# Expert phase: the sync queue's path for unused slot groups and the Pool queue's closing copy

A Trainium2 kernel in raw Bass, reviewed for correctness before it was run.

## The reference

~~~python
import numpy as np
import jax
import jax.numpy as jnp
def _softmax(x, axis=-1):
    return jax.nn.softmax(x, axis=axis)
def _gelu(x):
    return jax.nn.gelu(x, approximate=True)
def _silu(x):
    return jax.nn.silu(x)
def _sigmoid(x):
    return jax.nn.sigmoid(x)
def _layernorm(x, axis=-1, eps=1e-05):
    m = jnp.mean(x, axis=axis, keepdims=True)
    v = jnp.var(x, axis=axis, keepdims=True)
    return (x - m) / jnp.sqrt(v + eps)
def _scatter_add(tgt, idx, src, axis=0):
    return tgt.at[idx].add(src)
def _segment_sum(src, seg, n):
    return jax.ops.segment_sum(src, seg, n)
kernel_name = 'mk_adaln_d1_jaxref_r4_43455f'
def setup_inputs(seed: int=0):
    np.random.seed(seed)
    _w = jnp.asarray
    def _L0_attn_setup():
        import jax, jax.numpy as jnp
        import numpy as np
        HID = 512
        D_SSM = 1024
        G = 1
        S = 128
        H = 64
        P = D_SSM // H
        K = 4
        EPS = 1e-05
        CONV_DIM = D_SSM + 2 * G * S
        PROJ = 2 * D_SSM + 2 * G * S + H
        MULT = [0.25, 0.5, 0.75, 1.0, 1.25]
        def _mup_vector():
            v = np.ones(PROJ, np.float32)
            gs = G * S
            v[:D_SSM] *= MULT[0]
            v[D_SSM:2 * D_SSM] *= MULT[1]
            v[2 * D_SSM:2 * D_SSM + gs] *= MULT[2]
            v[2 * D_SSM + gs:2 * D_SSM + 2 * gs] *= MULT[3]
            v[2 * D_SSM + 2 * gs:] *= MULT[4]
            return jnp.asarray(v)
        def _reference_tuple_inner(hidden_states, residual, W_in, conv_w, conv_b, A_log, D, dt_bias, norm_w, W_out, mup_vector):
            B, L, _ = hidden_states.shape
            Hg = H // G
            proj = hidden_states @ W_in * mup_vector
            z, xBC, dt = jnp.split(proj, [D_SSM, D_SSM + CONV_DIM], axis=-1)
            xp = jnp.pad(xBC, ((0, 0), (K - 1, 0), (0, 0)))
            conv = conv_b + sum((conv_w[:, k] * xp[:, k:k + L] for k in range(K)))
            xBC = jax.nn.silu(conv)
            x = xBC[..., :D_SSM].reshape(B, L, G, Hg, P)
            Bm = xBC[..., D_SSM:D_SSM + G * S].reshape(B, L, G, S)
            Cm = xBC[..., D_SSM + G * S:].reshape(B, L, G, S)
            dt = jax.nn.softplus(dt + dt_bias).reshape(B, L, G, Hg)
            dA = jnp.exp(dt * (-jnp.exp(A_log)).reshape(G, Hg))
            xs = (x.transpose(1, 0, 2, 3, 4), Bm.transpose(1, 0, 2, 3), Cm.transpose(1, 0, 2, 3), dA.transpose(1, 0, 2, 3), dt.transpose(1, 0, 2, 3))
            def step(state, inp):
                x_t, B_t, C_t, dA_t, dt_t = inp
                state = state * dA_t[..., None, None] + (dt_t[..., None] * x_t)[..., None] * B_t[:, :, None, None, :]
                y_t = jnp.einsum('bghps,bgs->bghp', state, C_t)
                return (state, y_t)
            state0 = jnp.zeros((B, G, Hg, P, S), hidden_states.dtype)
            _, ys = jax.lax.scan(step, state0, xs)
            y = ys.transpose(1, 0, 2, 3, 4) + D.reshape(G, Hg)[..., None] * x
            y = y.reshape(B, L, D_SSM)
            g = y * jax.nn.silu(z)
            g = g * jax.lax.rsqrt(jnp.mean(jnp.square(g), axis=-1, keepdims=True) + EPS) * norm_w
            out = g @ W_out
            return (out, residual)
        key = jax.random.key(seed)
        ks = jax.random.split(key, 10)
        B, L = (2, 512)
        return {'hidden_states': jax.random.normal(ks[0], (B, L, HID), jnp.float32), 'residual': jax.random.normal(ks[1], (B, L, HID), jnp.float32), 'W_in': jax.random.normal(ks[2], (HID, PROJ), jnp.float32) * 0.02, 'conv_w': jax.random.normal(ks[3], (CONV_DIM, K), jnp.float32) * 0.2, 'conv_b': jax.random.normal(ks[4], (CONV_DIM,), jnp.float32) * 0.02, 'A_log': jax.random.uniform(ks[5], (H,), jnp.float32, 0.0, 1.0), 'D': jax.random.normal(ks[6], (H,), jnp.float32) * 0.5, 'dt_bias': jax.random.normal(ks[7], (H,), jnp.float32) * 0.5, 'norm_w': jnp.ones((D_SSM,), jnp.float32), 'W_out': jax.random.normal(ks[8], (D_SSM, HID), jnp.float32) * 0.02, 'mup_vector': _mup_vector()}
    _L0_attn_in = _L0_attn_setup()
    def _L0_ffn_setup():
        import jax, jax.numpy as jnp
        import numpy as np
        SWIGLU_ALPHA = 1.702
        SWIGLU_LIMIT = 7.0
        B, S, H, E, K, I = (2, 512, 512, 32, 4, 256)
        key = jax.random.key(seed)
        ks = jax.random.split(key, 8)
        return {'hidden_states': jax.random.normal(ks[0], (B, S, H), jnp.float32), 'gate_w': jax.random.normal(ks[1], (E, H), jnp.float32) * 0.02, 'gate_b': jnp.zeros((E,), jnp.float32), 'w_gate': jax.random.normal(ks[2], (E, H, I), jnp.float32) * 0.02, 'b_gate': jnp.zeros((E, I), jnp.float32), 'w_up': jax.random.normal(ks[3], (E, H, I), jnp.float32) * 0.02, 'b_up': jnp.zeros((E, I), jnp.float32), 'w_down': jax.random.normal(ks[4], (E, I, H), jnp.float32) * 0.02, 'b_down': jnp.zeros((E, H), jnp.float32)}
    _L0_ffn_in = _L0_ffn_setup()
    _L0_c = _w((lambda *s: np.random.randn(*s).astype(np.float32) * 0.05)(4, 512))
    _L0_wmod = _w((lambda *s: np.random.randn(*s).astype(np.float32) * 0.05)(512, 6 * 512) * 512 ** (-0.5))
    _d = {'L0_attn_hidden_states': _L0_attn_in['hidden_states'], 'L0_attn_residual': _L0_attn_in['residual'], 'L0_attn_W_in': _L0_attn_in['W_in'], 'L0_attn_conv_w': _L0_attn_in['conv_w'], 'L0_attn_conv_b': _L0_attn_in['conv_b'], 'L0_attn_A_log': _L0_attn_in['A_log'], 'L0_attn_D': _L0_attn_in['D'], 'L0_attn_dt_bias': _L0_attn_in['dt_bias'], 'L0_attn_norm_w': _L0_attn_in['norm_w'], 'L0_attn_W_out': _L0_attn_in['W_out'], 'L0_attn_mup_vector': _L0_attn_in['mup_vector'], 'L0_ffn_gate_w': _L0_ffn_in['gate_w'], 'L0_ffn_gate_b': _L0_ffn_in['gate_b'], 'L0_ffn_w_gate': _L0_ffn_in['w_gate'], 'L0_ffn_b_gate': _L0_ffn_in['b_gate'], 'L0_ffn_w_up': _L0_ffn_in['w_up'], 'L0_ffn_b_up': _L0_ffn_in['b_up'], 'L0_ffn_w_down': _L0_ffn_in['w_down'], 'L0_ffn_b_down': _L0_ffn_in['b_down'], 'L0_c': _L0_c, 'L0_wmod': _L0_wmod}
    _x0 = _d['L0_attn_hidden_states']
    _d['L0_attn_hidden_states'] = jax.random.normal(jax.random.fold_in(jax.random.key(seed), 1), (4, 512, 512), dtype=_x0.dtype)
    del _x0
    return _d
def reference(L0_attn_hidden_states, L0_attn_residual, L0_attn_W_in, L0_attn_conv_w, L0_attn_conv_b, L0_attn_A_log, L0_attn_D, L0_attn_dt_bias, L0_attn_norm_w, L0_attn_W_out, L0_attn_mup_vector, L0_ffn_gate_w, L0_ffn_gate_b, L0_ffn_w_gate, L0_ffn_b_gate, L0_ffn_w_up, L0_ffn_b_up, L0_ffn_w_down, L0_ffn_b_down, L0_c, L0_wmod):
    def _L0_attn_ref(hidden_states, residual, W_in, conv_w, conv_b, A_log, D, dt_bias, norm_w, W_out, mup_vector):
        import jax, jax.numpy as jnp
        import numpy as np
        HID = 512
        D_SSM = 1024
        G = 1
        S = 128
        H = 64
        P = D_SSM // H
        K = 4
        EPS = 1e-05
        CONV_DIM = D_SSM + 2 * G * S
        PROJ = 2 * D_SSM + 2 * G * S + H
        MULT = [0.25, 0.5, 0.75, 1.0, 1.25]
        def _mup_vector():
            v = np.ones(PROJ, np.float32)
            gs = G * S
            v[:D_SSM] *= MULT[0]
            v[D_SSM:2 * D_SSM] *= MULT[1]
            v[2 * D_SSM:2 * D_SSM + gs] *= MULT[2]
            v[2 * D_SSM + gs:2 * D_SSM + 2 * gs] *= MULT[3]
            v[2 * D_SSM + 2 * gs:] *= MULT[4]
            return jnp.asarray(v)
        def _reference_tuple_inner(hidden_states, residual, W_in, conv_w, conv_b, A_log, D, dt_bias, norm_w, W_out, mup_vector):
            B, L, _ = hidden_states.shape
            Hg = H // G
            proj = hidden_states @ W_in * mup_vector
            z, xBC, dt = jnp.split(proj, [D_SSM, D_SSM + CONV_DIM], axis=-1)
            xp = jnp.pad(xBC, ((0, 0), (K - 1, 0), (0, 0)))
            conv = conv_b + sum((conv_w[:, k] * xp[:, k:k + L] for k in range(K)))
            xBC = jax.nn.silu(conv)
            x = xBC[..., :D_SSM].reshape(B, L, G, Hg, P)
            Bm = xBC[..., D_SSM:D_SSM + G * S].reshape(B, L, G, S)
            Cm = xBC[..., D_SSM + G * S:].reshape(B, L, G, S)
            dt = jax.nn.softplus(dt + dt_bias).reshape(B, L, G, Hg)
            dA = jnp.exp(dt * (-jnp.exp(A_log)).reshape(G, Hg))
            xs = (x.transpose(1, 0, 2, 3, 4), Bm.transpose(1, 0, 2, 3), Cm.transpose(1, 0, 2, 3), dA.transpose(1, 0, 2, 3), dt.transpose(1, 0, 2, 3))
            def step(state, inp):
                x_t, B_t, C_t, dA_t, dt_t = inp
                state = state * dA_t[..., None, None] + (dt_t[..., None] * x_t)[..., None] * B_t[:, :, None, None, :]
                y_t = jnp.einsum('bghps,bgs->bghp', state, C_t)
                return (state, y_t)
            state0 = jnp.zeros((B, G, Hg, P, S), hidden_states.dtype)
            _, ys = jax.lax.scan(step, state0, xs)
            y = ys.transpose(1, 0, 2, 3, 4) + D.reshape(G, Hg)[..., None] * x
            y = y.reshape(B, L, D_SSM)
            g = y * jax.nn.silu(z)
            g = g * jax.lax.rsqrt(jnp.mean(jnp.square(g), axis=-1, keepdims=True) + EPS) * norm_w
            out = g @ W_out
            return (out, residual)
        return _reference_tuple_inner(hidden_states, residual, W_in, conv_w, conv_b, A_log, D, dt_bias, norm_w, W_out, mup_vector)[0]
    def _L0_ffn_ref(hidden_states, gate_w, gate_b, w_gate, b_gate, w_up, b_up, w_down, b_down):
        import jax, jax.numpy as jnp
        import numpy as np
        SWIGLU_ALPHA = 1.702
        SWIGLU_LIMIT = 7.0
        B, S, H, E, K, I = (2, 512, 512, 32, 4, 256)
        Bb, Ss, Hh = hidden_states.shape
        x = hidden_states.reshape(-1, Hh)
        logits = x @ gate_w.T + gate_b
        topk_logits, topk_idx = jax.lax.top_k(logits, K)
        topk_weight = jax.nn.softmax(topk_logits.astype(jnp.float32), axis=-1)
        flat_idx = topk_idx.reshape(-1)
        xs = jnp.repeat(x, K, axis=0)
        order = jnp.argsort(flat_idx)
        xt = xs[order]
        gid = flat_idx[order]
        group_sizes = jnp.bincount(flat_idx, length=E).astype(jnp.int32)
        gate = jax.lax.ragged_dot(xt, w_gate, group_sizes) + b_gate[gid]
        up = jax.lax.ragged_dot(xt, w_up, group_sizes) + b_up[gid]
        gate = jnp.minimum(gate, SWIGLU_LIMIT)
        up = jnp.clip(up, -SWIGLU_LIMIT, SWIGLU_LIMIT)
        glu = gate * jax.nn.sigmoid(SWIGLU_ALPHA * gate)
        activated = (up + 1.0) * glu
        outs = jax.lax.ragged_dot(activated, w_down, group_sizes) + b_down[gid]
        inv = jnp.argsort(order)
        outs = outs[inv].reshape(-1, K, Hh)
        y = jnp.sum(outs * topk_weight[..., None], axis=1).astype(x.dtype)
        return y.reshape(Bb, Ss, Hh)
    x = L0_attn_hidden_states
    mod = (_silu(L0_c) @ L0_wmod).reshape(L0_c.shape[0], 6, 1, -1)
    sa, ca, ga, sb, cb, gb = (mod[:, 0], mod[:, 1], mod[:, 2], mod[:, 3], mod[:, 4], mod[:, 5])
    ga = (2 * (ga >= 0) - 1) * jnp.maximum(jnp.abs(ga), 0.25)
    gb = (2 * (gb >= 0) - 1) * jnp.maximum(jnp.abs(gb), 0.25)
    h = _layernorm(x, axis=-1) * (1 + ca) + sa
    x = x + ga * _L0_attn_ref(h, L0_attn_residual, L0_attn_W_in, L0_attn_conv_w, L0_attn_conv_b, L0_attn_A_log, L0_attn_D, L0_attn_dt_bias, L0_attn_norm_w, L0_attn_W_out, L0_attn_mup_vector)
    h = _layernorm(x, axis=-1) * (1 + cb) + sb
    x = x + gb * _L0_ffn_ref(h, L0_ffn_gate_w, L0_ffn_gate_b, L0_ffn_w_gate, L0_ffn_b_gate, L0_ffn_w_up, L0_ffn_b_up, L0_ffn_w_down, L0_ffn_b_down)
    return x
_drawn_inputs = setup_inputs
def setup_inputs(seed=0):
    import zlib
    import numpy as np
    out = dict(_drawn_inputs(seed))
    spreads = {'L0_attn_norm_w': (1.0, 0.6),
     'L0_ffn_gate_b': (0.0, 0.8),
     'L0_ffn_b_gate': (0.0, 0.8),
     'L0_ffn_b_up': (0.0, 0.8),
     'L0_ffn_b_down': (0.0, 0.623)}
    factors = {'L0_attn_conv_b': 3.924,
     'L0_attn_A_log': 8.0,
     'L0_attn_dt_bias': 8.0,
     'L0_ffn_gate_w': 3.45,
     'L0_ffn_w_gate': 4.982,
     'L0_ffn_w_up': 8.0,
     'L0_ffn_w_down': 4.654}
    for name, (base, spread) in spreads.items():
        noise = np.random.default_rng([zlib.crc32(name.encode()), seed]).standard_normal(out[name].shape)
        drawn = base * np.exp(spread * noise) if base else spread * noise
        out[name] = jnp.asarray(drawn.astype(out[name].dtype))
    for name, factor in factors.items():
        out[name] = (out[name] * factor).astype(out[name].dtype)
    return out
~~~

## The kernel before

This version passed the check below.

Parts that the change does not touch are left out, as marked.

~~~python
from contextlib import ExitStack
import numpy as np
import concourse.bass as bass
from concourse import mybir
F32 = mybir.dt.float32
BF16 = mybir.dt.bfloat16
I32 = mybir.dt.int32
U32 = mybir.dt.uint32
ALU = mybir.AluOpType
ACT = mybir.ActivationFunctionType
AX = mybir.AxisListType
P = 128
BATCH, SEQ, HID = 4, 512, 512
KH = HID // P
DI = 1024
HEADS, HD = 64, 16
STATE = 128
TAPS = 4
CONV = DI + 2 * STATE
NCH = CONV // P
PROJ = 2 * DI + 2 * STATE + HEADS
NQ = SEQ // P
NT = BATCH * NQ
EXP, TOPK, FF = 32, 4, 256
SLOTS = 96
RING = 4
AHEAD = RING - 1
WEXP = KH * 2 * FF + 2 * HID
EPS = 1e-5
GRP = 8
NG = HEADS // GRP
DEC = 3 + 12
ROWS = DEC + P // 2
FAR = -32768.0
LOWEST = -88.0
CH = [8, 9, 0, 1, 2, 3, 4, 5, 6, 7]
TURNED = [0] + list(range(2, NCH))
# ... lines 38 to 75 left out
def build(nc, ins, out):
    x, cT, wmod, w_in, w_out, convp, vecs, mup, nw, dcol, gwT, wexp, bexp = ins
    order_a, place, stage_a = plan_banks()
    mod_d = nc.dram_tensor("mod_d", [BATCH, 6 * HID], F32, kind="Internal").ap()
    cum_d = nc.dram_tensor("cum_d", [HEADS, 3, SEQ], BF16, kind="Internal").ap()
    x2_d = nc.dram_tensor("x2_d", [NT * P, HID], F32, kind="Internal").ap()
    h2_d = nc.dram_tensor("h2_d", [NT * P, HID], F32, kind="Internal").ap()
    with ExitStack() as whole:
        def sb(name, shape, dt=F32, ctx=whole):
            return ctx.enter_context(nc.sbuf_tensor(name, shape, dt))
        def sem(name):
            return whole.enter_context(nc.semaphore(name))
        bank = [whole.enter_context(nc.psum_tensor(f"bank{i}", [P, 512], F32)) for i in range(8)]
# ... lines 89 to 93 left out
        mixer(nc, place, order_a, stage_a, x, cT, wmod, w_in, w_out, convp, vecs, mup, nw, dcol, gwT,
              mod_d, cum_d, x2_d, h2_d, bank, ident, upto, ones, top_v, top_i)
        experts(nc, wexp, bexp, mod_d, x2_d, h2_d, out, bank, ident, upto, ones, top_v, top_i)
def mixer(nc, place, order_a, stage_a, x, cT, wmod, w_in, w_out, convp, vecs, mup, nw, dcol, gwT,
          mod_d, cum_d, x2_d, h2_d, bank, ident, upto, ones, top_v, top_i):
    with ExitStack() as ctx:
        def sb(name, shape, dt=F32):
            return ctx.enter_context(nc.sbuf_tensor(name, shape, dt))
        def sem(name):
            return ctx.enter_context(nc.semaphore(name))
# ... lines 104 to 117 left out
        BT = sb("BT", [P, SEQ])
        CT = sb("CT", [P, SEQ])
# ... lines 120 to 149 left out
        M = [pre[:, :, :].rearrange("p a t -> p (a t)")[:, i * GRP * P:(i + 1) * GRP * P] for i in range(2)]
# ... lines 151 to 174 left out
        with ExitStack() as setup:
          one_of_4 = setup.enter_context(nc.sbuf_tensor("one_of_4", [ROWS, 4, P], BF16))
          two_of_t = setup.enter_context(nc.sbuf_tensor("two_of_t", [ROWS, 4, P], BF16))
# ... lines 178 to 299 left out
        S = {n: sem(n) for n in names}
# ... lines 301 to 820 left out
def experts(nc, wexp, bexp, mod_d, x2_d, h2_d, out, bank, ident, upto, ones, top_v, top_i):
    TK = NT * TOPK
    COLS = SLOTS + 4
    perm_d = nc.dram_tensor("perm_d", [P * SLOTS, 1], I32, kind="Internal").ap()
    ys_d = nc.dram_tensor("ys_d", [SLOTS * P, HID], F32, kind="Internal").ap()
    with ExitStack() as ctx:
        def sb(name, shape, dt=F32, c=ctx):
            return c.enter_context(nc.sbuf_tensor(name, shape, dt))
        def sem(name):
            return ctx.enter_context(nc.semaphore(name))
        idx = sb("idx", [P, COLS], I32)
        tab_e = sb("tab_e", [1, COLS], I32)
        tab_n = sb("tab_n", [1, COLS], I32)
        tab_r = sb("tab_r", [1, COLS + 1], I32)
        tab_u = sb("tab_u", [1, SLOTS // 4], I32)
        dest = sb("dest", [P, TK], I32)
        wts = sb("wts", [P, TK])
        with ExitStack() as rt:
            def tb(name, shape, dt=F32):
                return sb(name, shape, dt, rt)
            iota_e = tb("iota_e", [P, EXP])
            iota_s = tb("iota_s", [P, COLS])
            tok = tb("tok", [P, NT], I32)
            zero = tb("zero", [P, SLOTS], I32)
            topf = tb("topf", [P, TK])
            hot = tb("hot", [P, TK, EXP])
            chosen = tb("chosen", [P, NT, EXP])
            acc = tb("acc", [P, NT + 1, EXP])
            cnt_i = tb("cnt_i", [P, EXP], I32)
            ntf = tb("ntf", [P, EXP])
            cin = tb("cin", [P, EXP])
            base = tb("base", [P, EXP])
            pos = tb("pos", [P, NT, EXP])
            destf = tb("destf", [P, TK])
            desti = tb("desti", [P, TK], I32)
            hi_i = tb("hi_i", [P, TK], I32)
            addr = tb("addr", [P, TK], I32)
            cmp = tb("cmp", [P, COLS, EXP])
            used = tb("used", [1, SLOTS // 4])
            before = tb("before", [P, P])
            eid = tb("eid", [P, COLS])
            new = tb("new", [P, COLS])
            cnew = tb("cnew", [P, COLS])
            ev = tb("ev", [P, TK])
            ws = tb("ws", [P, NT])
            r_const = sem("r_const")
            r_step = sem("r_step")
            r_chosen = sem("r_chosen")
            r_pos = sem("r_pos")
            r_addr = sem("r_addr")
            r_zero = sem("r_zero")
            r_ev = sem("r_ev")
            r_exp = sem("r_exp")
            r_scat = sem("r_scat")
            r_idx = sem("r_idx")
            with nc.Block() as block:
                @block.gpsimd
                def _(pool):
                    nc.gpsimd.iota(iota_e[:, :], pattern=[[1, EXP]], base=0, channel_multiplier=0,
                                   allow_small_or_imprecise_dtypes=True).then_inc(r_const, 1)
                    nc.gpsimd.iota(iota_s[:, :], pattern=[[1, COLS]], base=0, channel_multiplier=0,
                                   allow_small_or_imprecise_dtypes=True).then_inc(r_const, 1)
                    nc.gpsimd.iota(tok[:, :], pattern=[[P, NT]], base=0, channel_multiplier=1).then_inc(r_const, 1)
                    nc.gpsimd.memset(zero[:, :], 0).then_inc(r_const, 1)
                    nc.gpsimd.memset(idx[:, SLOTS:], 0).then_inc(r_const, 1)
                    pool.wait_ge(r_zero, 16)
                    pool.wait_ge(r_addr, 1)
                    for c in range(TK):
                        pool.indirect_dma_start(perm_d, bass.IndirectOffsetOnAxis(addr[:, c:c + 1], 0),
                                                tok[:, c // TOPK:c // TOPK + 1], None).then_inc(r_scat, 16)
                @block.sync
                def _(sp):
                    sp.wait_ge(r_const, 5)
                    sp.dma_start(perm_d.rearrange("(p s) o -> p (s o)", p=P), zero[:, :]).then_inc(r_zero, 16)
                    sp.wait_ge(r_scat, 16 * TK)
                    sp.dma_start(idx[:, 0:SLOTS], perm_d.rearrange("(p s) o -> p (s o)", p=P)).then_inc(r_idx, 16)
                    sp.wait_ge(r_idx, 16)
                @block.scalar
                def _(act):
                    act.wait_ge(r_ev, 1)
                    nc.scalar.activation(ev[:, :], ev[:, :], ACT.Exp).then_inc(r_exp, 1)
                @block.tensor
                def _(pe):
                    pe.wait_ge(r_chosen, 1)
                    nc.tensor.matmul(bank[0][:, :], before[:, :], chosen[:, :, :].rearrange("p t e -> p (t e)"),
                                     start=True, stop=False)
                    nc.tensor.matmul(bank[0][:, :], ones[:, :], acc[:, 0:NT, :].rearrange("p t e -> p (t e)"),
                                     start=False, stop=True)
                    nc.tensor.matmul(bank[1][:, 0:EXP], ones[:, :], acc[:, NT, :], start=True,
                                     stop=True).then_inc(r_pos, 1)
                @block.vector
                def _(dve):
                    steps = [0]
                    def link(instruction):
                        steps[0] += 1
                        instruction.then_inc(r_step, 1)
                        dve.wait_ge(r_step, steps[0])
                    def col(ap, n):
                        return ap.rearrange("p (c o) -> p c o", o=1).broadcast_to([P, ap.shape[1], n])
                    def row(ap, n):
                        return ap.rearrange("p (o e) -> p o e", o=1).broadcast_to([P, n, ap.shape[1]])
                    link(nc.vector.tensor_tensor(before[:, :], upto[:, :], ident[:, :], ALU.subtract))
                    e4 = ev[:, :].rearrange("p (t k) -> p t k", k=TOPK)
                    nc.vector.tensor_tensor(e4, top_v[:, :, :], top_v[:, :, 0:1].broadcast_to([P, NT, TOPK]),
                                            ALU.subtract).then_inc(r_ev, 1)
                    link(nc.vector.tensor_copy(topf[:, :].rearrange("p (t k) -> p t k", k=TOPK), top_i[:, :, :]))
                    dve.wait_ge(r_const, 5)
                    link(nc.vector.tensor_tensor(hot[:, :, :], row(iota_e[:, :], TK), col(topf[:, :], EXP),
                                                 ALU.is_equal))
                    link(nc.vector.tensor_reduce(chosen[:, :, :], hot[:, :, :].rearrange("p (t k) e -> p t e k", k=TOPK),
                                                 AX.X, ALU.add))
                    link(nc.vector.memset(acc[:, 0, :], 0.0))
                    for t in range(NT):
                        ins = nc.vector.tensor_tensor(acc[:, t + 1, :], acc[:, t, :], chosen[:, t, :], ALU.add)
                        if t == NT - 1:
                            ins.then_inc(r_chosen, 1)
                        else:
                            link(ins)
                    dve.wait_ge(r_exp, 1)
                    link(nc.vector.tensor_reduce(ws[:, :], e4, AX.X, ALU.add))
                    link(nc.vector.reciprocal(ws[:, :], ws[:, :]))
                    link(nc.vector.tensor_tensor(wts[:, :].rearrange("p (t k) -> p t k", k=TOPK), e4,
                                                 col(ws[:, :], TOPK), ALU.mult))
                    dve.wait_ge(r_pos, 1)
                    link(nc.vector.tensor_scalar(cnt_i[:, :], bank[1][:, 0:EXP], float(P - 1), None, ALU.add))
                    link(nc.vector.tensor_scalar(cnt_i[:, :], cnt_i[:, :], 7, None, ALU.logical_shift_right))
                    link(nc.vector.tensor_copy(ntf[:, :], cnt_i[:, :]))
                    link(nc.vector.tensor_tensor_scan(cin[:, :], ones[:, 0:EXP], ntf[:, :], 0.0, ALU.mult, ALU.add))
                    link(nc.vector.tensor_tensor(base[:, :], cin[:, :], ntf[:, :], ALU.subtract))
                    link(nc.vector.scalar_tensor_tensor(out=pos[:, :, :], in0=row(base[:, :], NT), scalar=float(P),
                                                        in1=bank[0][:, :].rearrange("p (t e) -> p t e", e=EXP),
                                                        op0=ALU.mult, op1=ALU.add))
                    link(nc.vector.tensor_tensor(hot[:, :, :].rearrange("p (t k) e -> p t k e", k=TOPK),
                                                 hot[:, :, :].rearrange("p (t k) e -> p t k e", k=TOPK),
                                                 pos[:, :, :].rearrange("p t (o e) -> p t o e", o=1)
                                                 .broadcast_to([P, NT, TOPK, EXP]), ALU.mult))
                    link(nc.vector.tensor_reduce(destf[:, :], hot[:, :, :], AX.X, ALU.add))
                    link(nc.vector.tensor_copy(desti[:, :], destf[:, :]))
                    link(nc.vector.tensor_scalar(hi_i[:, :], desti[:, :], 7, None, ALU.logical_shift_right))
                    link(nc.vector.tensor_scalar(desti[:, :], desti[:, :], P - 1, None, ALU.bitwise_and))
                    nc.vector.scalar_tensor_tensor(out=addr[:, :], in0=desti[:, :], scalar=float(SLOTS), in1=hi_i[:, :],
                                                   op0=ALU.mult, op1=ALU.add).then_inc(r_addr, 1)
                    link(nc.vector.tensor_scalar(dest[:, :], destf[:, :], float(P), None, ALU.add))
                    link(nc.vector.tensor_tensor(cmp[:, :, :], row(cin[:, :], COLS), col(iota_s[:, :], EXP), ALU.is_le))
                    link(nc.vector.tensor_reduce(eid[:, :], cmp[:, :, :], AX.X, ALU.add))
                    link(nc.vector.tensor_scalar(eid[:, :], eid[:, :], float(EXP - 1), None, ALU.min))
                    link(nc.vector.memset(new[:, 0:1], 1.0))
                    link(nc.vector.tensor_tensor(new[:, 1:], eid[:, 1:], eid[:, 0:COLS - 1], ALU.not_equal))
                    link(nc.vector.tensor_copy(tab_e[:, :], eid[0:1, :]))
                    link(nc.vector.tensor_tensor(eid[:, :], iota_s[:, :], cin[:, EXP - 1:EXP].broadcast_to([P, COLS]),
                                                 ALU.is_lt))
                    link(nc.vector.tensor_tensor(new[:, :], new[:, :], eid[:, :], ALU.mult))
                    link(nc.vector.tensor_tensor_scan(cnew[:, :], ones[:, 0:COLS], new[:, :], -1.0, ALU.mult, ALU.add))
                    link(nc.vector.tensor_copy(tab_n[:, :], new[0:1, :]))
                    link(nc.vector.tensor_tensor(used[:, :], cin[0:1, EXP - 1:EXP].broadcast_to([1, SLOTS // 4]),
                                                 iota_s[0:1, 0:SLOTS].rearrange("p (j u) -> p j u", u=4)[:, :, 0],
                                                 ALU.is_ge))
                    link(nc.vector.tensor_copy(tab_u[:, :], used[:, :]))
                    link(nc.vector.memset(tab_r[:, 0:1], 0))
                    link(nc.vector.tensor_copy(tab_r[:, 1:], cnew[0:1, :]))
                    link(nc.vector.tensor_scalar(tab_r[:, :], tab_r[:, :], RING - 1, None, ALU.bitwise_and))
        with ExitStack() as ex:
            def eb(name, shape, dt=F32):
                return sb(name, shape, dt, ex)
            wr = eb("wr", [P, RING, WEXP])
            br = eb("br", [P, RING, 2 * FF + HID])
            xg = [eb(f"xg{i}", [P, HID]) for i in range(2)]
            idc = [eb(f"idc{i}", [P, 1], I32) for i in range(2)]
            spent = eb("spent", [P, 1], I32)
            blank = eb("blank", [P, HID])
            xT = [eb(f"xT{i}", [P, KH * P]) for i in range(2)]
            gu = [eb(f"gu{i}", [P, 2 * FF]) for i in range(2)]
            sg = [eb(f"sg{i}", [P, FF]) for i in range(2)]
            ac = [eb(f"ac{i}", [P, FF]) for i in range(2)]
            aT = [eb(f"aT{i}", [P, 2 * P]) for i in range(2)]
            yo = [eb(f"yo{i}", [P, HID]) for i in range(2)]
            w_in_ring = [sem(f"w_in_ring{i}") for i in range(4)]
            gathered = [sem(f"gathered{i}") for i in range(2)]
            stored = [sem(f"stored{i}") for i in range(2)]
            blank_set = sem("blank_set")
            idx_first = sem("idx_first")
            idx_set = sem("idx_set")
            x_turned = sem("x_turned")
            x_ready = sem("x_ready")
            gu_made = sem("gu_made")
            gu_read = sem("gu_read")
            clamped = sem("clamped")
            sig_made = sem("sig_made")
            act_made = sem("act_made")
            act_turned = sem("act_turned")
            act_ready = sem("act_ready")
            y_made = sem("y_made")
            y_read = sem("y_read")
            e_step = sem("e_step")
            XTB, GUB, ATB, YB = bank[0:2], bank[2:4], bank[4:6], bank[6:8]
            with nc.Block() as block:
                @block.sync
                def _(sp):
                    def load(i, u):
                        e = sp.value_load(tab_e[0:1, bass.ds(i, 1)], min_val=0, max_val=EXP - 1)
                        n = sp.value_load(tab_n[0:1, bass.ds(i, 1)], min_val=0, max_val=1)
                        r = sp.value_load(tab_r[0:1, bass.ds(i + 1, 1)], min_val=0, max_val=RING - 1)
                        sp.dma_start(wr[:, bass.ds(r, 1), :].rearrange("p o w -> p (o w)"),
                                     wexp[bass.ds(e, 1)].rearrange("o p w -> (o p) w"),
                                     cond=(n == 1)).then_inc(w_in_ring[u % 4], 16)
                        sp.dma_start(br[:, bass.ds(r, 1), :].rearrange("p o w -> p (o w)"),
                                     bexp[bass.ds(e, 1), :].broadcast_to([P, 2 * FF + HID]),
                                     cond=(n == 1)).then_inc(w_in_ring[u % 4], 16)
                    for i in range(AHEAD):
                        load(i, i)
                    sp.wait_ge(blank_set, 1)
                    with sp.Fori(0, SLOTS // 4) as j:
                        used = sp.value_load(tab_u[0:1, bass.ds(j, 1)], min_val=0, max_val=1)
                        with sp.If(used == 1):
                            for u in range(4):
                                i = 4 * j + u
                                sp.wait_ge(y_read, i + 3)
                                sp.dma_start(ys_d[bass.ds(i * P, P), :], yo[u % 2][:, :]).then_inc(stored[u % 2], 16)
                                load(i + AHEAD, u + AHEAD)
                        with sp.Else():
                            for u in range(4):
                                i = 4 * j + u
                                sp.dma_start(ys_d[bass.ds(i * P, P), :], blank[:, :]).then_inc(stored[u % 2], 16)
                                load(i + AHEAD, u + AHEAD)
                    for k in range(2):
                        sp.wait_ge(stored[k], 16 + 16 * SLOTS // 2)
                    for u in range(4):
                        sp.wait_ge(w_in_ring[u], 32 * (SLOTS // 4 + (u < AHEAD)))
                @block.gpsimd
                def _(pool):
                    def gather(i, u, copied, count):
                        nc.gpsimd.tensor_copy(idc[u % 2][:, :], idx[:, bass.ds(i, 1)]).then_inc(copied, 1)
                        pool.wait_ge(e_step, 1)
                        pool.wait_ge(copied, count)
                        pool.indirect_dma_start(xg[u % 2][:, :], None, h2_d,
                                                bass.IndirectOffsetOnAxis(idc[u % 2][:, :], 0)).then_inc(gathered[u % 2], 16)
                    gather(0, 0, idx_first, 1)
                    gather(1, 1, idx_first, 2)
                    with pool.Fori(0, SLOTS // 4) as j:
                        used = pool.value_load(tab_u[0:1, bass.ds(j, 1)], min_val=0, max_val=1)
                        with pool.If(used == 1):
                            for u in range(4):
                                i = 4 * j + u
                                pool.wait_ge(x_turned, i + 1)
                                gather(i + 2, u, idx_set, i + 1)
                            pool.wait_ge(gathered[0], 32 * j + 48)
                            pool.wait_ge(gathered[1], 32 * j + 48)
                            nc.gpsimd.tensor_copy(spent[:, :], idx[:, bass.ds(i, 1)])
                @block.tensor
                def _(pe):
                    def turn_x(v, count):
                        pe.wait_ge(gathered[v], count)
                        for k in range(KH):
                            last = nc.tensor.transpose(XTB[v][:, k * P:(k + 1) * P], xg[v][:, k * P:(k + 1) * P],
                                                       ident[:, :])
                        last.then_inc(x_turned, 1)
                    turn_x(0, 16)
                    with pe.Fori(0, SLOTS // 4) as j:
                        used = pe.value_load(tab_u[0:1, bass.ds(j, 1)], min_val=0, max_val=1)
                        with pe.If(used == 1):
                            for u in range(4):
                                i = 4 * j + u
                                r = pe.value_load(tab_r[0:1, bass.ds(i + 1, 1)], min_val=0, max_val=RING - 1)
                                rp = pe.value_load(tab_r[0:1, bass.ds(i, 1)], min_val=0, max_val=RING - 1)
                                pe.wait_ge(w_in_ring[u], 32 * j + 32)
                                pe.wait_ge(x_ready, i + 1)
                                pe.wait_ge(gu_read, i + 1)
                                for k in range(KH):
                                    last = nc.tensor.matmul(GUB[u % 2][:, :], xT[u % 2][:, k * P:(k + 1) * P],
                                                            wr[:, bass.ds(r, 1), k * 512:(k + 1) * 512]
                                                            .rearrange("p o w -> p (o w)"),
                                                            start=(k == 0), stop=(k == KH - 1))
                                last.then_inc(gu_made, 1)
                                v = (u + 1) % 2
                                pe.wait_ge(act_made, i + 1)
                                pe.wait_ge(act_ready, i + 1)
                                for k in range(2):
                                    last = nc.tensor.transpose(ATB[v][:, k * P:(k + 1) * P], ac[v][:, k * P:(k + 1) * P],
                                                               ident[:, :])
                                last.then_inc(act_turned, 1)
                                turn_x(v, 32 * j + 16 * ((u + 1) // 2 + 1))
                                pe.wait_ge(act_ready, i + 3)
                                pe.wait_ge(y_read, i + 1)
                                for k in range(2):
                                    last = nc.tensor.matmul(YB[v][:, :], aT[v][:, k * P:(k + 1) * P],
                                                            wr[:, bass.ds(rp, 1), 2048 + k * 512:2048 + (k + 1) * 512]
                                                            .rearrange("p o w -> p (o w)"), start=(k == 0), stop=(k == 1))
                                last.then_inc(y_made, 1)
                @block.scalar
                def _(act):
                    def x_out(i, u):
                        act.wait_ge(x_turned, i + 1)
                        nc.scalar.activation(xT[u % 2][:, :], XTB[u % 2][:, :], ACT.Copy).then_inc(x_ready, 1)
                    x_out(0, 0)
                    with act.Fori(0, SLOTS // 4) as j:
                        used = act.value_load(tab_u[0:1, bass.ds(j, 1)], min_val=0, max_val=1)
                        with act.If(used == 1):
                            for u in range(4):
                                i = 4 * j + u
                                v = (u + 1) % 2
                                act.wait_ge(act_turned, i + 1)
                                nc.scalar.activation(aT[v][:, :], ATB[v][:, 0:2 * P], ACT.Copy).then_inc(act_ready, 1)
                                act.wait_ge(clamped, i + 1)
                                nc.scalar.activation(sg[u % 2][:, :], gu[u % 2][:, 0:FF], ACT.Sigmoid,
                                                     scale=1.702).then_inc(sig_made, 1)
                                x_out(i + 1, u + 1)
                @block.vector
                def _(dve):
                    for k in range(2):
                        nc.vector.memset(yo[k][:, :], 0.0).then_inc(stored[k], 16)
                    nc.vector.memset(blank[:, :], 0.0).then_inc(blank_set, 1)
                    nc.vector.memset(ac[0][:, :], 0.0).then_inc(gu_read, 2)
                    nc.vector.memset(aT[1][:, :], 0.0).then_inc(act_ready, 2)
                    nc.vector.memset(aT[0][:, :], 0.0).then_inc(y_read, 2)
                    nc.vector.memset(ac[1][:, :], 0.0).then_inc(act_made, 1)
                    nc.vector.memset(sg[0][:, :], 0.0).then_inc(e_step, 1)
                    with dve.Fori(0, SLOTS // 4) as j:
                        used = dve.value_load(tab_u[0:1, bass.ds(j, 1)], min_val=0, max_val=1)
                        with dve.If(used == 1):
                            for u in range(4):
                                i = 4 * j + u
                                v = (u + 1) % 2
                                r = dve.value_load(tab_r[0:1, bass.ds(i + 1, 1)], min_val=0, max_val=RING - 1)
                                rp = dve.value_load(tab_r[0:1, bass.ds(i, 1)], min_val=0, max_val=RING - 1)
                                c = u % 2
                                dve.wait_ge(gu_made, i + 1)
                                ins = nc.vector.tensor_tensor(gu[c][:, :], GUB[c][:, :],
                                                              br[:, bass.ds(r, 1), 0:512].rearrange("p o w -> p (o w)"), ALU.add)
                                ins.then_inc(gu_read, 1)
                                dve.wait_ge(gu_read, i + 3)
                                nc.vector.tensor_scalar(gu[c][:, 0:FF], gu[c][:, 0:FF], 7.0, None, ALU.min).then_inc(clamped, 1)
                                nc.vector.tensor_scalar(gu[c][:, FF:], gu[c][:, FF:], 7.0, -7.0, ALU.min,
                                                        ALU.max).then_inc(e_step, 1)
                                dve.wait_ge(sig_made, i + 1)
                                dve.wait_ge(clamped, i + 1)
                                nc.vector.tensor_tensor(sg[c][:, :], sg[c][:, :], gu[c][:, 0:FF], ALU.mult).then_inc(e_step, 1)
                                dve.wait_ge(e_step, 2 * i + 3)
                                nc.vector.scalar_tensor_tensor(out=ac[c][:, :], in0=gu[c][:, FF:], scalar=1.0, in1=sg[c][:, :],
                                                               op0=ALU.add, op1=ALU.mult).then_inc(act_made, 1)
                                dve.wait_ge(y_made, i + 1)
                                dve.wait_ge(stored[c], 32 * j + 16 * (u // 2 + 1))
                                nc.vector.tensor_tensor(yo[c][:, :], YB[v][:, :],
                                                        br[:, bass.ds(rp, 1), 512:1024].rearrange("p o w -> p (o w)"),
                                                        ALU.add).then_inc(y_read, 1)
        with ExitStack() as cb:
            def kb(name, shape, dt=F32):
                return sb(name, shape, dt, cb)
            yk = [kb(f"yk{i}", [P, TOPK, HID]) for i in range(2)]
            xr = [kb(f"xr{i}", [P, HID]) for i in range(2)]
            d4 = [kb(f"d4{i}", [P, TOPK], I32) for i in range(2)]
            w4 = [kb(f"w4{i}", [P, TOPK]) for i in range(2)]
            ac2 = [kb(f"ac2{i}", [P, HID]) for i in range(2)]
            gb = kb("gb", [P, BATCH, HID])
            c_gb = sem("c_gb")
            c_d4 = sem("c_d4")
            c_y = [sem(f"c_y{i}") for i in range(2)]
            c_x = [sem(f"c_x{i}") for i in range(2)]
            c_out = [sem(f"c_out{i}") for i in range(2)]
            c_done = sem("c_done")
            c_step = sem("c_step")
            with nc.Block() as block:
                @block.gpsimd
                def _(pool):
                    with pool.Fori(0, BATCH) as b:
                        for u in range(NQ):
                            t = NQ * b + u
                            pool.wait_ge(c_done, t + 1)
                            nc.gpsimd.tensor_copy(d4[u % 2][:, :], dest[:, bass.ds(t * TOPK, TOPK)]).then_inc(c_d4, 1)
                            pool.wait_ge(c_gb, 16 * BATCH)
                            pool.wait_ge(c_d4, t + 1)
                            for k in range(TOPK):
                                pool.indirect_dma_start(yk[u % 2][:, k, :], None, ys_d,
                                                        bass.IndirectOffsetOnAxis(d4[u % 2][:, k:k + 1], 0)) \
                                    .then_inc(c_y[u % 2], 16)
                @block.sync
                def _(sp):
                    for b in range(BATCH):
                        sp.dma_start(gb[:, b, :], mod_d[b:b + 1, 5 * HID:6 * HID].broadcast_to([P, HID])).then_inc(c_gb, 16)
                    with sp.Fori(0, BATCH) as b:
                        for u in range(NQ):
                            t = NQ * b + u
                            sp.wait_ge(c_done, t + 1)
                            sp.dma_start(xr[u % 2][:, :], x2_d[bass.ds(t * P, P), :]).then_inc(c_x[u % 2], 16)
                    for k in range(2):
                        sp.wait_ge(c_out[k], 16 + 16 * NT // 2)
                @block.scalar
                def _(act):
                    with act.Fori(0, BATCH) as b:
                        for u in range(NQ):
                            act.wait_ge(c_done, NQ * b + u + 3)
                            act.dma_start(out[bass.ds(b, 1), u * P:(u + 1) * P, :].rearrange("o p d -> (o p) d"),
                                          ac2[u % 2][:, :]).then_inc(c_out[u % 2], 16)
                @block.vector
                def _(dve):
                    nc.vector.memset(w4[0][:, :], 0.0).then_inc(c_done, 2)
                    for k in range(2):
                        nc.vector.memset(ac2[k][:, :], 0.0).then_inc(c_out[k], 16)
                    dve.wait_ge(c_done, 2)
                    dve.wait_ge(c_out[1], 16)
                    dve.wait_ge(c_gb, 16 * BATCH)
                    with dve.Fori(0, BATCH) as b:
                        for u in range(NQ):
                            t = NQ * b + u
                            c = u % 2
                            n = [0]
                            def link(instruction):
                                n[0] += 1
                                instruction.then_inc(c_step, 1)
                                dve.wait_ge(c_step, t * 6 + n[0])
                            link(nc.vector.tensor_copy(w4[c][:, :], wts[:, bass.ds(t * TOPK, TOPK)]))
                            dve.wait_ge(c_y[c], 128 * b + 64 * (u // 2 + 1))
                            dve.wait_ge(c_out[c], 32 * b + 16 * (u // 2 + 1))
                            link(nc.vector.tensor_scalar(ac2[c][:, :], yk[c][:, 0, :], w4[c][:, 0:1], None, ALU.mult))
# ... lines 1234 to 1241 left out
def layouts(i):
# ... lines 1243 to 1252 left out
    return {
# ... lines 1254 to 1257 left out
        "wexp": np.concatenate([gate_up, down], axis=2),
        "bexp": np.concatenate([f["ffn_b_gate"], f["ffn_b_up"], f["ffn_b_down"]], axis=1),
    }
def kernel(**inputs):
# ... lines 1262 to 1265 left out
    for name, a in layouts(inputs).items():
        a = np.ascontiguousarray(a)
        arrays[f"in_{name}"] = a
        args.append(nc.dram_tensor(f"in_{name}", a.shape, mybir.dt.from_np(a.dtype), kind="ExternalInput").ap())
    out = nc.dram_tensor("out_0", (BATCH, SEQ, HID), F32, kind="ExternalOutput").ap()
# ... lines 1271 to 1273 left out
~~~

## The change

Slot groups past the last occupied tile have no expert weights to fetch, so the sync engine need not read three table entries per slot there. The unused branch now issues two small conditional transfers that are never taken. They only advance the weight-ring semaphores by the same amount as a real load. On the Pool engine, the closing copy of each used group reads a fixed index column instead of a register-addressed one, which removes dynamic addressing from that instruction.

~~~diff
--- before.py
+++ after.py
@@ -987,8 +987,9 @@
             xg = [eb(f"xg{i}", [P, HID]) for i in range(2)]
             idc = [eb(f"idc{i}", [P, 1], I32) for i in range(2)]
             spent = eb("spent", [P, 1], I32)
             blank = eb("blank", [P, HID])
+            idle = eb("idle", [1, 1])
             xT = [eb(f"xT{i}", [P, KH * P]) for i in range(2)]
             gu = [eb(f"gu{i}", [P, 2 * FF]) for i in range(2)]
             sg = [eb(f"sg{i}", [P, FF]) for i in range(2)]
             ac = [eb(f"ac{i}", [P, FF]) for i in range(2)]
@@ -1040,9 +1041,11 @@
                         with sp.Else():
                             for u in range(4):
                                 i = 4 * j + u
                                 sp.dma_start(ys_d[bass.ds(i * P, P), :], blank[:, :]).then_inc(stored[u % 2], 16)
-                                load(i + AHEAD, u + AHEAD)
+                                for _ in range(2):
+                                    sp.dma_start(idle[:, :], bexp[0:1, 0:1], cond=(used == 1)) \
+                                        .then_inc(w_in_ring[(u + AHEAD) % 4], 16)
                     for k in range(2):
                         sp.wait_ge(stored[k], 16 + 16 * SLOTS // 2)
                     for u in range(4):
                         sp.wait_ge(w_in_ring[u], 32 * (SLOTS // 4 + (u < AHEAD)))
@@ -1064,9 +1067,9 @@
                                 pool.wait_ge(x_turned, i + 1)
                                 gather(i + 2, u, idx_set, i + 1)
                             pool.wait_ge(gathered[0], 32 * j + 48)
                             pool.wait_ge(gathered[1], 32 * j + 48)
-                            nc.gpsimd.tensor_copy(spent[:, :], idx[:, bass.ds(i, 1)])
+                            nc.gpsimd.tensor_copy(spent[:, :], idc[0][:, :])
                 @block.tensor
                 def _(pe):
                     def turn_x(v, count):
                         pe.wait_ge(gathered[v], count)
~~~

## The check

The check is the build for the chip, then a run in the instruction-level simulator with its race detector on. The run must end, and the outputs must be finite and agree with the reference within bounds. The ways it can end:

A. it passes
B. a data race: two accesses to the same memory (SBUF, PSUM or DRAM) that nothing orders, a PSUM bank conflict among them
C. a semaphore race: a wait that different increments can meet, or an increment or clear that is not ordered with a wait and can change what the wait sees
D. deadlock or hang: instructions wait on each other for ever, whether the build finds the cycle, the simulator stops, or the run times out
E. NaN or inf turns up in an output or on the way
F. wrong values: finite, but they differ from the reference by more than the check allows
G. a read of memory that was never written or still holds another tile's data, or an access out of bounds
H. the build refuses the kernel: no space, an operand or instruction that the hardware rules do not allow, or a check of the builder such as low-precision accumulation
I. the chip stops the program with an error

## The review, before the run

**Skipped loads.** `used` is `cin[EXP-1] >= 4j`, so the Else branch runs only when the tile total is below 4j. The removed `load(i + AHEAD, ...)` looked at slots 4j+3 to 4j+6. There `new` has been multiplied by `iota_s < total`, so `tab_n` is 0. Those loads never moved data, and no weight fetch is lost.

**Ring semaphore counts.** The old load added 16 for `wr` and 16 for `br` to `w_in_ring[(u+3) % 4]`. The new loop issues two transfers of 16 to the same semaphore. Over 24 groups each ring semaphore gets 24·32, plus 32 from the prologue for u < 3. The closing wait `32 * (SLOTS // 4 + (u < AHEAD))` is met exactly. Skipped transfers already had to increment, because PE waits `32 * j + 32` even for slots with n = 0.

**Early increments.** In the last used group sync waits on `y_read` for all four steps before reaching any Else. PE has therefore passed its ring waits, and the added counts cannot release one early.

**Writes to `idle`.** Many transfers name the same four bytes with no order between them. In Else `used` is 0, so `cond=(used == 1)` is false and none lands. The earlier version had the same form: repeated n = 0 loads named one `wr` slot that PE was reading, and it passed. Untaken transfers are evidently not counted as accesses.

**Build of the conditional transfer.** The earlier conditional transfers shown had register addresses on both sides; this one is fully static. Shapes match at [1,1] F32, `bexp` is F32, and `used` is a `value_load` result like `n`. A refusal of a static address with `cond` is possible, but nothing shown suggests one.

**Space.** `wr` takes 48 KiB per partition, `br` 16 KiB, and the rest about 25 KiB. Four more bytes fit. `idle` is never read, so its unwritten contents cannot spread.

**Pool copy, read after write.** `spent` now reads `idc[0]`, last written by the u = 2 gather's copy. That gather performs `pool.wait_ge(copied, count)` with count 4j+3, and u = 3 waits again. The value is complete. The indirect DMA only reads `idc[0]`, and the `gathered` waits precede the copy.

**Pool copy, write after read.** This is the place that deserves the least trust. The next Pool engine instruction in a following used group is the u = 0 gather's `tensor_copy(idc[0], ...)`. The `spent` copy has no `then_inc`. The wait between them, `x_turned >= 4(j+1)+1`, is produced by PE after `gathered[0] >= 32j+48` and does not depend on `spent`. Only Pool program order separates the read from the overwrite.

Both instructions cover [128,1] on the same partitions, so each Q7 core reads and writes its own 16 partitions. The Trainium skill's GPSIMD Engine Reference describes the stale hazard as one core reading what a different core wrote in the preceding instruction. Here each core starts the write only after finishing its share of the read. The old source, `idx`, was constant during this phase, so the hazard is new. A detector that demands a semaphore for every same-engine conflict would report it.

**`spent` and the rest.** `spent` is never consumed, so its contents cannot reach the output. Its repeated writes are separated by the `idx_set` waits, as before. Gather counts are 16 + 32(j+1) = 32j+48 per parity, unchanged.

**Deadlock.** No wait was added or removed. The Else branch now has fewer sequencer reads and the same increments.

**Values.** Weights, routing tables, `ys_d` stores of `blank`, and PSUM banks are untouched. Numerics cannot move, and no NaN source appears.

The remaining doubt is the Pool write-after-read, which in-order execution on matching partitions closes.

A 54%, B 32%, C 2%, D 2%, E 1%, F 1%, G 1%, H 6%, I 1%.

Forecast: A

## The result

The version failed with a data race.

~~~text
RaceCondition: Single-core race (core 0)
WRITE(idc0) without proper synchronization with prior op READ(idc0) which is Pool instruction #270, but this WRITE is only synchronized with Pool instructions through #268.
Prior Instruction I-3171 :  PL TensorCopy wait:S[gathered1]>=R[Pool_tmp_3167] out=[dt.int32@spent_set:[[1, 128], [1, 1]]] in=[dt.int32@idc0_set:[[1, 128], [1, 1]]] 
Current Instruction I-3114 :  PL TensorCopy out=[dt.int32@idc0_set:[[1, 128], [1, 1]]] in=[dt.int32@idx_set:R[Pool_tmp_3119][[100, 128], [1, 1]]]  update:S[idx_set]++1
~~~

## The repair

A later version passed the same check. Against the failing version:

~~~diff
--- before.py
+++ after.py
@@ -1062,19 +1062,19 @@
                     with pool.Fori(0, SLOTS // 4) as j:
                         used = pool.value_load(tab_u[0:1, bass.ds(j, 1)], min_val=0, max_val=1)
                         with pool.If(used == 1):
                             for u in range(4):
                                 i = 4 * j + u
                                 pool.wait_ge(x_turned, i + 1)
                                 gather(i + 2, u, idx_set, i + 1)
                             pool.wait_ge(gathered[0], 32 * j + 48)
                             pool.wait_ge(gathered[1], 32 * j + 48)
-                            nc.gpsimd.tensor_copy(spent[:, :], idc[0][:, :])
+                            nc.gpsimd.tensor_copy(spent[:, :], idx[:, bass.ds(i + 3, 1)])
                 @block.tensor
                 def _(pe):
                     def turn_x(v, count):
                         pe.wait_ge(gathered[v], count)
                         for k in range(KH):
                             last = nc.tensor.transpose(XTB[v][:, k * P:(k + 1) * P], xg[v][:, k * P:(k + 1) * P],
                                                        ident[:, :])
                         last.then_inc(x_turned, 1)
                     turn_x(0, 16)
~~~

## Why

The fault is one line on the Pool engine: `nc.gpsimd.tensor_copy(spent[:, :], idc[0][:, :])`. It makes `spent` a reader of `idc[0]` at the end of every used trip, and it carries no `then_inc`. The first instruction of the next used trip that touches `idc[0]` is the u = 0 gather's `nc.gpsimd.tensor_copy(idc[u % 2][:, :], idx[:, bass.ds(i, 1)])`, which overwrites it.

Order of events on Pool, with i = 4j + u:

1. In trip j, the u = 3 gather copies a column into `idc[1]`, raises `idx_set`, waits on that copy and issues its indirect DMA.
2. Pool waits for both `gathered` semaphores at 32j + 48, then runs the `spent` copy, which reads `idc[0]`.
3. In trip j + 1, if it is used, Pool waits for `x_turned` at 4(j + 1) + 1 = 4j + 5, then writes `idc[0]`.

The wait in step 3 says nothing about step 2. `x_turned` reaches 4j + 5 through one increment before the loop and four per trip. The last comes from `turn_x(v, ...)` at u = 3 with v = 0, which waits for `gathered[0]` at 32j + 48. That value is 16 from the prologue, 32j from earlier trips and 32 from trip j. All of it can be present before the `spent` copy starts, so PE's increment does not depend on that copy.

This matches the tool text. The prior operation is the `spent` copy reading `idc0_set`, carrying the `gathered1` wait. The current one writes `idc0_set` and updates `idx_set`. The write is "only synchronized with Pool instructions through #268", while the read is #270.

If the tool counts the indirect DMA, #268 is the u = 3 copy, the last Pool copy whose semaphore Pool had waited on, and #269 is that DMA. The numbers fit this, but the message does not spell it out. The u = 2 write of the next trip is not exposed. By then Pool has waited on two later `idx_set` increments, which cover everything before them in the tool's "through" sense.

The repair changes one line: the copy reads `idx[:, bass.ds(i + 3, 1)]`. In the loop printed here nothing writes `idx`; it is filled in the routing phase. The pair of conflicting accesses is gone, so this is a cure and not a silenced check. The column is 4j + 6, at most 98 of 100, so it is in bounds.

The move from `i` to `i + 3` is not what removes the race. The earlier version read `idx` at column `i` and passed. The runs do not show what the different column is for.

The sync engine's change has nothing to do with the failure. The `idle` buffer and the two transfers with `cond=(used == 1)` are kept in the version that passed.

The message does not name the loop trip that first raised the report.

## On a chip

Probably only the checker objects. The Trainium skill's GPSIMD Engine Reference says a Q7 core serves its own 16 partitions and starts the next Pool instruction after finishing its share of the last; both copies here span the same 128 partitions, so each core finishes reading its part of `idc[0]` before overwriting it. By the code, nothing reads `spent`, so even a late read would not reach the output; no run on a chip is shown.

## The review in hindsight

The review found the exact pair. It wrote that "Only Pool program order separates the read from the overwrite" and that a detector demanding a semaphore for every same-engine conflict "would report it". It gave B 32% but forecast A.

The step that went wrong is the closing one: "The remaining doubt is the Pool write-after-read, which in-order execution on matching partitions closes." That is an argument about the chip. The check is a simulator run with a race detector, and the review assumed without checking that this detector accepts program order on one engine.

The code held a hint, though not proof, against that assumption. In the routing phase, `link(nc.vector.tensor_copy(tab_e[:, :], eid[0:1, :]))` makes the Vector engine wait for its own read of `eid` before the next instruction overwrites `eid`. `gather` also waits on Pool's own copy with `pool.wait_ge(copied, count)`, there before the indirect DMA reads what the copy wrote. The earlier source, `idx`, needed no such wait because nothing in the loop writes it. Moving the read to a buffer rewritten each trip, with no semaphore on the reader, broke that pattern.

The review's account of the sync engine's change stood: that part is unchanged in the version that passed.

## What to carry to other kernels

When a change gives an instruction a new source buffer, list every later writer of that buffer, including those after the loop's back edge, and name the wait or explicit drain that carries the read's completion to each. The race detector here did not accept program order on the Pool engine as that ordering, even for a write after a read over the same partitions. An instruction with no increment of its own cannot be waited on directly, so examine each conflicting access that can follow it before a wait on some later increment, beginning with the first in the next trip. A dummy or closing read of memory that the loop does not write has no later writer in the loop to be ordered against.
